# A change to a kernel

A Trainium2 kernel in Tile for eight cores. Each change is traced through the code before it is run; then its result is given, and at the end why.

## The inputs

From the reference program:

~~~python
kernel_name = 'mk_seq_preln_d1_jaxref_r8_476f52'
_drawn_inputs = setup_float32
def setup_float32(seed: int=0):
    np.random.seed(seed)
    _w = jnp.asarray
    def _L0_attn_setup():
        import jax, jax.numpy as jnp
        import numpy as np
        D_MODEL = 256
        GN_EPS = 1e-05
        key = jax.random.key(0)
        ks = jax.random.split(key, 6)
        B, T, D = (4, 256, D_MODEL)
        s = 1.0 / np.sqrt(D)
        return {'x': jax.random.normal(ks[0], (B, T, D), dtype=jnp.float32), 'Wr': jax.random.normal(ks[1], (D, D), dtype=jnp.float32) * s, 'Wk': jax.random.normal(ks[2], (D, D), dtype=jnp.float32) * s, 'Wv': jax.random.normal(ks[3], (D, D), dtype=jnp.float32) * s, 'Wo': jax.random.normal(ks[4], (D, D), dtype=jnp.float32) * s, 'decay': jnp.ones((D,), dtype=jnp.float32) * 0.99, 'gn_weight': jnp.ones((D,), dtype=jnp.float32), 'gn_bias': jnp.zeros((D,), dtype=jnp.float32)}
    _L0_attn_in = _L0_attn_setup()
    def _L0_ffn_setup():
        import jax, jax.numpy as jnp
        import numpy as np
        B, S, D, H = (8, 512, 256, 640)
        def ternarize_weight(w):
            abs_mean = jnp.maximum(jnp.mean(jnp.abs(w)), 1e-05)
            thr = 0.7 * abs_mean
            one = jnp.ones((), dtype=w.dtype)
            q = jnp.where(w > thr, one, jnp.where(w < -thr, -one, jnp.zeros((), dtype=w.dtype)))
            return w + jax.lax.stop_gradient(q * abs_mean - w)
        key = jax.random.key(0)
        k1, k2, k3 = jax.random.split(key, 3)
        x = jax.random.normal(k1, (B, S, D), dtype=jnp.float32)
        w_fc = jax.random.normal(k2, (H, D), dtype=jnp.float32) / np.sqrt(D).astype(np.float32)
        w_proj = jax.random.normal(k3, (D, H), dtype=jnp.float32) / np.sqrt(H).astype(np.float32)
        return {'x': x, 'w_fc': w_fc, 'w_proj': w_proj}
    _L0_ffn_in = _L0_ffn_setup()
    _d = {'L0_attn_x': _L0_attn_in['x'], 'L0_attn_Wr': _L0_attn_in['Wr'], 'L0_attn_Wk': _L0_attn_in['Wk'], 'L0_attn_Wv': _L0_attn_in['Wv'], 'L0_attn_Wo': _L0_attn_in['Wo'], 'L0_attn_decay': _L0_attn_in['decay'], 'L0_attn_gn_weight': _L0_attn_in['gn_weight'], 'L0_attn_gn_bias': _L0_attn_in['gn_bias'], 'L0_ffn_w_fc': _L0_ffn_in['w_fc'], 'L0_ffn_w_proj': _L0_ffn_in['w_proj']}
    _x0 = _d['L0_attn_x']
    _d['L0_attn_x'] = jax.random.normal(jax.random.fold_in(jax.random.key(0), 1), (8, 256, 256), dtype=_x0.dtype)
    del _x0
    return _d
def setup_float32(seed=0):
    import zlib
    import numpy as np
    out = dict(_drawn_inputs(seed))
    spreads = {'L0_attn_decay': (0.9900000095367432, 0.2),
     'L0_attn_gn_weight': (1.0, 0.2),
     'L0_attn_gn_bias': (0.0, 0.1)}
    factors = {}
    for name, (base, spread) in spreads.items():
        noise = np.random.default_rng([zlib.crc32(name.encode()), seed]).standard_normal(out[name].shape)
        drawn = base * np.exp(spread * noise) if base else spread * noise
        out[name] = jnp.asarray(drawn.astype(out[name].dtype))
    for name, factor in factors.items():
        out[name] = (out[name] * factor).astype(out[name].dtype)
    return out
def setup_inputs():
    return {k: jnp.asarray(v).astype(jnp.bfloat16) for k, v in setup_float32(0).items()}
~~~

## The kernel

This version passes the check below.

~~~python
from concourse import mybir
from concourse.libnrt import PhysicalAddress, logical_to_physical_core_id
from concourse.masks import make_identity
from concourse.replica_groups import get_dma_mask_from_physical
BF = mybir.dt.bfloat16
F32 = mybir.dt.float32
ACT = mybir.ActivationFunctionType
ALU = mybir.AluOpType
AX = mybir.AxisListType
STORES = (
    ("sync", 0, 0, 1),
    ("sync", 1, 0, 1),
    ("scalar", 0, 1, 2),
    ("sync", 0, 2, 6),
    ("sync", 0, 6, 8),
    ("scalar", 1, 4, 6),
    ("scalar", 1, 1, 4),
    ("sync", 1, 6, 8),
)
GROUPS = [s[1:] for s in STORES if s[2]]
LN1E10 = 23.025850929940457
LN1E7 = 16.118095550958317
def input_shard_spec():
    ranks = ("core_a", "core_b", "hbm")
    return {
        "L0_attn_x": (ranks, None, None),
        "L0_ffn_w_fc": (ranks, None),
        "L0_ffn_w_proj": (ranks, None),
    }
def route(arm, src_rank):
    root = arm.logical - arm.logical % 8
    src = logical_to_physical_core_id(root + src_rank, arm.node_id_4, trn_type="TRN2")
    dst = logical_to_physical_core_id(root, arm.node_id_4, trn_type="TRN2")
    pa = PhysicalAddress.from_phys(dst, node_id=arm.node_id_4)
    return pa, get_dma_mask_from_physical(src, dst)
def kernel(tc, ins, outs):
    nc = tc.nc
    pid = nc.partition_id()
    out = outs[0]
    V, A, P, T = nc.vector, nc.scalar, nc.gpsimd, nc.tensor
    with tc.sbuf_pool(name="sb", bufs=1) as sb, tc.psum_pool(name="ps", bufs=1) as ps:
        def S(shape, dt, name):
            return sb.tile(shape, dt, name=name)
        def bank(tag, shape, name, dt=F32):
            return ps.tile(shape, dt, name=name, tag=tag)
        every = [S([128, b - a, 256], BF, f"every{n}{a}") for n, a, b in GROUPS]
        res = [S([128, 256], BF, f"res{n}")[:] for n in range(2)]
        mineA = S([128, 2], F32, "mineA")
        everA = S([128, 8, 2], F32, "everA")
        mineF = S([128, 2, 80], BF, "mineF")
        everF = S([128, 2, 8, 80], BF, "everF")
        mineP = S([128, 5, 32], BF, "mineP")
        everP = S([128, 8, 5, 32], BF, "everP")
        with (
            tc.manual_schedule(),
            tc.collective(
                replica_groups=[list(range(8))],
                shared_outs=[everA[:], everF[:], everP[:]] + [e[:] for e in every],
                sems=3 + len(GROUPS),
            ) as cc,
        ):
            def load(name, src, shape, pat, **kw):
                t = S(shape, BF, name)
                nc.sync.dma_start(out=t[:], in_=src.rearrange(pat, **kw) if pat else src)
                return t
            x = load("x", ins["L0_attn_x"][0], [128, 2, 256], "(n p) d -> p n d", p=128)
            wr = load("wr", ins["L0_attn_Wr"], [128, 2, 256], "(n p) d -> p n d", p=128)
            wk = load("wk", ins["L0_attn_Wk"], [128, 2, 256], "(n p) d -> p n d", p=128)
            wv = load("wv", ins["L0_attn_Wv"], [128, 2, 256], "(n p) d -> p n d", p=128)
            dcol = load("dcol", ins["L0_attn_decay"], [128, 2], "(n p) -> p n", p=128)
            wab = S([128, 2, 160], BF, "wab")
            def flatload(queue, i, w):
                queue.dma_start(out=wab[:, i, :], in_=ins["L0_ffn_w_" + w][:, :].flatten().rearrange("(p f) -> p f", p=128))
            flatload(nc.sync, 0, "fc")
            wo = load("wo", ins["L0_attn_Wo"], [128, 2, 256], "(n p) d -> p n d", p=128)
            fc = load("fc", ins["L0_ffn_w_fc"][:, :], [80, 256], None)
            A.preload_act_table_set("natural_log_exp_and_others")
            wide = S([128, 256], BF, "wide")
            V.memset(wide[:], 0.0)
            negb = S([128, 128], BF, "negb")
            V.memset(negb[:], -1.0 / 65536.0)
            posb = S([128, 128], BF, "posb")
            V.memset(posb[:], 1.0 / 65536.0)
            onesw = S([128, 128], F32, "onesw")
            V.memset(onesw[:], 1.0 / 163840.0)
            onec = S([128, 3], BF, "onec")
            for i, c in enumerate((1.0 / 256.0, 1.0, -1.0 / 256.0)):
                V.memset(onec[:, i : i + 1], c)
            ident = S([128, 128], BF, "ident")
            make_identity(nc, ident[:])
            flatload(P, 1, "proj")
            iota = S([128, 256], F32, "iota")
            P.iota(iota[:], pattern=[[-1, 256]], base=0, channel_multiplier=0, allow_small_or_imprecise_dtypes=True)
            pj = S([32, 640], BF, "pj")
            P.dma_start(out=pj[:], in_=ins["L0_ffn_w_proj"][:, :])
            gwc = S([128, 2], BF, "gwc")
            P.dma_start(out=gwc[:], in_=ins["L0_attn_gn_weight"].rearrange("(n p) -> p n", p=128))
            gbc = S([128, 2], BF, "gbc")
            P.dma_start(out=gbc[:], in_=ins["L0_attn_gn_bias"].rearrange("(n p) -> p n", p=128))
            def warm(k, tag, n=128):
                pwarm = bank(tag, [128, 256], "pwarm")
                for _ in range(k):
                    T.matmul(pwarm[:, 0:n], lhsT=ident[:], rhs=wide[:, 0:n], start=True, stop=True)
            st1 = S([128, 2, 6], F32, "st1")
            mv1 = S([128, 2, 2], F32, "mv1")
            lv1 = S([128, 2], F32, "lv1")
            rs1 = S([128, 2], F32, "rs1")
            xn = S([128, 2, 256], BF, "xn")
            du = S([128, 2], F32, "du")
            de = S([128, 2], F32, "de")
            dlg = S([128, 2], F32, "dlg")
            dd = S([128, 2], F32, "dd")
            gg = [S([128, 256], F32, f"gg{m}") for m in range(2)]
            nm1 = S([128, 2], F32, "nm1")
            xnT = S([128, 2, 2, 128], BF, "xnT")
            wkT = S([128, 2, 2, 128], BF, "wkT")
            wvT = S([128, 2, 2, 128], BF, "wvT")
            wrT = S([128, 2, 2, 128], BF, "wrT")
            def flat(t):
                return t[:].rearrange("p a b c -> p (a b) c")
            def transposes(p, blocks):
                for j, b in enumerate(blocks):
                    T.transpose(p[:, j, :], b, ident[:])
            def wblocks(w):
                return [w[:, m, dk * 128 : dk * 128 + 128] for m in range(2) for dk in range(2)]
            def norm(n):
                V.tensor_scalar(out=xn[:, n, :], in0=x[:, n, :], scalar1=mv1[:, n, 0:1], scalar2=rs1[:, n : n + 1], op0=ALU.subtract, op1=ALU.mult)
            for n in range(2):
                V.bn_stats(out=st1[:, n, :], in_=x[:, n, :])
            for n in range(2):
                V.bn_aggr(out=mv1[:, n, :], in_=st1[:, n, :])
            warm(9, "B3")
            pwr = [bank(("B2", "B1")[m], [128, 2, 128], f"pwr{m}", BF) for m in range(2)]
            for m in range(2):
                transposes(pwr[m], wblocks(wr)[2 * m : 2 * m + 2])
            pwk = bank("B3", [128, 4, 128], "pwk", BF)
            transposes(pwk, wblocks(wk))
            pwv = bank("B4", [128, 4, 128], "pwv", BF)
            transposes(pwv, wblocks(wv))
            for n in range(2):
                A.activation(out=lv1[:, n : n + 1], in_=mv1[:, n, 1:2], func=ACT.Ln, bias=1e-5)
            for n in range(2):
                A.activation(out=rs1[:, n : n + 1], in_=lv1[:, n : n + 1], func=ACT.Exp, scale=-0.5)
            P.tensor_scalar(out=nm1[:], in0=mv1[:, :, 0], scalar1=-1.0, scalar2=1.0, op0=ALU.mult, op1=ALU.mult)
            V.tensor_copy(out=wrT[:, 0], in_=pwr[0][:])
            norm(0)
            norm(1)
            V.tensor_reduce(out=mineA[:], in_=wab[:], axis=AX.X, op=ALU.add, apply_absolute_value=True)
            woT = S([128, 2, 256], BF, "woT")
            woG = S([128, 2, 256], BF, "woG")
            xc = S([128, 2, 256], BF, "xc")
            def xcentre(n):
                P.tensor_scalar(out=xc[:, n, :], in0=x[:, n, :], scalar1=1.0, scalar2=nm1[:, n : n + 1], op0=ALU.mult, op1=ALU.add)
            xcentre(0)
            cc.remote_dma_broadcast_einops(everA[:], mineA[:], remote_sem=cc.sems[0], repeat="R p f -> S p R f")
            cc.wait_inc(cc.sems[0], 16, acquire=[everA[:]])
            xcentre(1)
            A.activation(out=du[:], in_=dcol[:], func=ACT.Relu, bias=LN1E7)
            A.copy(out=wrT[:, 1], in_=pwr[1][:])
            A.activation(out=de[:], in_=du[:], func=ACT.Exp, scale=-1.0, bias=LN1E7)
            A.copy(out=wkT[:, 0], in_=pwk[:, 0:2])
            A.activation(out=dlg[:], in_=de[:], func=ACT.Ln, bias=1.0)
            A.copy(out=wkT[:, 1], in_=pwk[:, 2:4])
            pxn = [bank("B5", [128, 2, 128], "pxn0", BF), bank("B6", [128, 2, 128], "pxn1", BF)]
            for n in range(2):
                transposes(pxn[n], [xn[:, n, dk * 128 : dk * 128 + 128] for dk in range(2)])
            V.tensor_copy(out=xnT[:, 0], in_=pxn[0][:])
            V.tensor_copy(out=xnT[:, 1], in_=pxn[1][:])
            V.tensor_copy(out=flat(wvT), in_=pwv[:])
            pwo = [bank(("B7", "B1")[m], [128, 2, 128], f"pwo{m}", BF) for m in range(2)]
            for m in range(2):
                transposes(pwo[m], [wo[:, q, m * 128 : m * 128 + 128] for q in range(2)])
            pws = bank("B0", [128, 2], "pws")
            for m in range(2):
                for q in range(2):
                    T.matmul(pws[:, m : m + 1], lhsT=wo[:, q, m * 128 : m * 128 + 128], rhs=onec[:, 2:3], start=(q == 0), stop=(q == 1))
            A.activation(out=gg[0][:], in_=iota[:], func=ACT.Exp, scale=dlg[:, 0:1], bias=LN1E10)
            A.activation(out=gg[1][:], in_=iota[:], func=ACT.Exp, scale=dlg[:, 1:2], bias=LN1E10)
            A.activation(out=dd[:], in_=dlg[:], func=ACT.Exp, scale=-1.0)
            def project(wT, m, tag, name):
                p = bank(tag, [128, 256], name)
                for dk in range(2):
                    T.matmul(p[:], lhsT=wT[:, m, dk, :], rhs=xnT[:, :, dk, :], start=(dk == 0), stop=(dk == 1))
                return p
            gwf = S([128, 2], F32, "gwf")
            P.tensor_copy(out=gwf[:], in_=gwc[:])
            pk0 = project(wkT, 0, "B2", "pk0")
            pk1 = project(wkT, 1, "B3", "pk1")
            pr0 = project(wrT, 0, "B5", "pr0")
            pv0 = project(wvT, 0, "B4", "pv0")
            pr1 = project(wrT, 1, "B6", "pr1")
            kg = [S([128, 256], F32, f"kg{m}") for m in range(2)]
            kvg = [S([128, 256], F32, f"kvg{m}") for m in range(2)]
            ss = [S([128, 256], BF, f"ss{m}") for m in range(2)]
            r = [S([128, 256], BF, f"r{m}") for m in range(2)]
            o = [S([128, 2, 128], BF, f"o{m}") for m in range(2)]
            def vkg(m, pk):
                V.scalar_tensor_tensor(out=kg[m][:], in0=gg[m][:], scalar=1.0, in1=pk[:], op0=ALU.min, op1=ALU.mult)
            def vkvg(m, pv):
                V.tensor_tensor(out=kvg[m][:], in0=kg[m][:], in1=pv[:], op=ALU.mult)
            def vscan(m):
                V.tensor_tensor_scan(out=ss[m][:], data0=dd[:, m : m + 1].broadcast_to([128, 256]), data1=kvg[m][:], initial=0.0, op0=ALU.mult, op1=ALU.add)
            def vout(m):
                V.tensor_tensor(out=o[m][:], in0=ss[m][:].rearrange("p (n t) -> p n t", n=2), in1=r[m][:].rearrange("p (n t) -> p n t", n=2), op=ALU.mult)
            nwb = S([128, 2], F32, "nwb")
            prs = (pr0, pr1)
            def gate(m, step):
                p = prs[m]
                kw = (dict(func=ACT.Relu, bias=40.0), dict(func=ACT.Exp, scale=-1.0, bias=40.0), dict(func=ACT.Ln, bias=1.0), dict(func=ACT.Exp, scale=-1.0))[step]
                A.activation(out=(r[m] if step == 3 else p)[:], in_=p[:], **kw)
            V.tensor_copy(out=woT[:, 0], in_=pwo[0][:].rearrange("p b c -> p (b c)"))
            A.copy(out=nwb[:], in_=pws[:])
            A.copy(out=woT[:, 1], in_=pwo[1][:].rearrange("p b c -> p (b c)"))
            pv1 = project(wvT, 1, "B7", "pv1")
            pw = bank("B0", [128, 320], "pw", BF)
            for dk in range(2):
                T.transpose(pw[:, dk * 80 : dk * 80 + 80], fc[:, dk * 128 : dk * 128 + 128], ident[0:80, 0:80])
            for h in range(5):
                T.transpose(pw[:, 160 + h * 32 : 160 + h * 32 + 32], pj[:, h * 128 : h * 128 + 128], ident[0:32, 0:32])
            vkg(0, pk0)
            vkg(1, pk1)
            vkvg(0, pv0)
            for m, step in ((0, 0), (0, 1), (1, 0), (0, 2), (1, 1), (0, 3), (1, 2), (1, 3)):
                gate(m, step)
            nwbb = S([128, 2], BF, "nwbb")
            P.tensor_copy(out=nwbb[:], in_=nwb[:])
            nwg = S([128, 2], F32, "nwg")
            P.tensor_tensor(out=nwg[:], in0=nwb[:], in1=gwf[:], op=ALU.mult)
            e4 = S([128, 4, 2], F32, "e4")
            e2 = S([128, 2, 2], F32, "e2")
            e1 = S([128, 2], F32, "e1")
            P.tensor_tensor(out=e4[:], in0=everA[:, 0:4], in1=everA[:, 4:8], op=ALU.add)
            P.tensor_tensor(out=e2[:], in0=e4[:, 0:2], in1=e4[:, 2:4], op=ALU.add)
            P.tensor_tensor(out=e1[:], in0=e2[:, 0], in1=e2[:, 1], op=ALU.add)
            for m in range(2):
                P.tensor_scalar(out=woG[:, m, :], in0=woT[:, m, :], scalar1=gwf[:, m : m + 1], scalar2=nwg[:, m : m + 1], op0=ALU.mult, op1=ALU.add)
            woS = S([128, 2, 256], BF, "woS")
            for m in range(2):
                P.tensor_scalar(out=woS[:, m, :], in0=woT[:, m, :], scalar1=gwf[:, m : m + 1], scalar2=1.0, op0=ALU.mult, op1=ALU.mult)
            thr = S([128, 2], F32, "thr")
            am1 = S([128, 2], F32, "am1")
            neg = [S([128, 160], BF, f"neg{i}") for i in range(2)]
            sc = S([128, 1], F32, "sc")
            ptot = bank("B1", [128, 2], "ptot")
            T.matmul(ptot[:], lhsT=onesw[:], rhs=e1[:], start=True, stop=True)
            pC = bank("B2", [128, 256], "pC")
            for m in range(2):
                T.matmul(pC[:], lhsT=gbc[:, m : m + 1].broadcast_to([128, 128]), rhs=woT[:, m, :], start=(m == 0), stop=(m == 1))
            pxc = [bank(("B4", "B7")[n], [128, 2, 128], f"pxc{n}") for n in range(2)]
            for n in range(2):
                for q in range(2):
                    T.matmul(pxc[n][:, q, :], lhsT=xc[:, n, q * 128 : q * 128 + 128], rhs=ident[:], start=True, stop=False)
                    for m in range(2):
                        gb = gbc[:, m : m + 1].broadcast_to([128, 128])
                        T.matmul(pxc[n][:, q, :], lhsT=woT[:, m, q * 128 : q * 128 + 128], rhs=gb, start=False, stop=False)
                        T.matmul(pxc[n][:, q, :], lhsT=nwbb[:, m : m + 1].broadcast_to([128, 128]), rhs=gb, start=False, stop=(m == 1))
            pB = bank("B5", [128, 256], "pB")
            for m in range(2):
                T.matmul(pB[:], lhsT=negb[:], rhs=woG[:, m, :], start=(m == 0), stop=(m == 1))
            xcT = [S([128, 2, 128], BF, f"xcT{n}") for n in range(2)]
            def negative(i):
                V.tensor_scalar(out=neg[i][:], in0=pw[:, i * 160 : i * 160 + 160], scalar1=-1.0, scalar2=thr[:, i : i + 1], op0=ALU.mult, op1=ALU.is_gt)
            def ternary(i, mine):
                V.scalar_tensor_tensor(out=mine[:].rearrange("p a b -> p (a b)"), in0=pw[:, i * 160 : i * 160 + 160], scalar=thr[:, i : i + 1], in1=neg[i][:], op0=ALU.is_gt, op1=ALU.subtract)
            vkvg(1, pv1)
            vscan(0)
            V.tensor_scalar(out=thr[:], in0=ptot[:], scalar1=1e-5, scalar2=0.7, op0=ALU.max, op1=ALU.mult)
            vscan(1)
            vout(0)
            negative(0)
            vout(1)
            pT = bank("B3", [128, 2, 2, 128], "pT")
            def outproj(m):
                for n in range(2):
                    for q in range(2):
                        T.matmul(pT[:, n, q, :], lhsT=woG[:, m, q * 128 : q * 128 + 128], rhs=o[m][:, n, :], start=(m == 0 and n == 0 and q == 0), stop=False)
            stat = S([128, 2], BF, "stat")
            sq = [S([128, 2, 128], BF, f"sq{m}") for m in range(2)]
            psum = bank("B1", [128, 1], "psum")
            def squares(m):
                with nc.allow_low_precision(reason="128 rounded parts of one sum"):
                    A.activation(out=sq[m][:], in_=o[m][:], func=ACT.Square, accum_out=stat[:, m : m + 1])
            def sums(m):
                for n in range(2):
                    T.matmul(psum[:], lhsT=o[m][:, n, :], rhs=onec[:, 1:2], start=(m == 0 and n == 0), stop=(m == 1 and n == 1))
            cB = S([128, 256], BF, "cB")
            A.copy(out=cB[:], in_=pC[:])
            squares(0)
            squares(1)
            nB = S([128, 256], BF, "nB")
            A.copy(out=nB[:], in_=pB[:])
            A.copy(out=xcT[1][:], in_=pxc[1][:])
            sums(0)
            outproj(0)
            sums(1)
            outproj(1)
            sumb = S([128, 1], BF, "sumb")
            ternary(0, mineF)
            cc.remote_dma_broadcast_einops(everF[:], mineF[:], remote_sem=cc.sems[1], repeat="R p a b -> S p a R b")
            cc.wait_inc(cc.sems[1], 16, acquire=[everF[:]])
            P.tensor_scalar(out=am1[:], in0=thr[:], scalar1=1.0 / 0.7, scalar2=1.0, op0=ALU.mult, op1=ALU.mult)
            P.tensor_scalar(out=sc[:], in0=am1[:, 0:1], scalar1=am1[:, 0:1], scalar2=am1[:, 1:2], op0=ALU.mult, op1=ALU.mult)
            xg = S([128, 2, 256], F32, "xg")
            for n in range(2):
                P.tensor_tensor(out=xg[:, n, :], in0=x[:, n, :], in1=cB[:], op=ALU.add)
            V.tensor_copy(out=sumb[:], in_=psum[:])
            pmu = bank("B1", [128, 2], "pmu")
            T.matmul(pmu[:, 0:1], lhsT=posb[:], rhs=sumb[:], start=True, stop=True)
            T.matmul(pmu[:, 1:2], lhsT=negb[:], rhs=sumb[:], start=True, stop=True)
            pE = bank("B2", [128, 1], "pE")
            for m in range(2):
                T.matmul(pE[:], lhsT=posb[:], rhs=stat[:, m : m + 1], start=(m == 0), stop=(m == 1))
            pO = [bank(("B6", "B5")[n], [128, 256], f"pO{n}") for n in range(2)]
            def tokens(n):
                for m in range(2):
                    T.matmul(pO[n][:], lhsT=o[m][:, n, :], rhs=woS[:, m, :], start=(m == 0), stop=False)
            tokens(0)
            for n in range(2):
                for q in range(2):
                    T.matmul(pT[:, n, q, :], lhsT=nB[:, q * 128 : q * 128 + 128], rhs=sumb[:].broadcast_to([128, 128]), start=False, stop=(n == 1 and q == 1))
            tokens(1)
            V.tensor_copy(out=xcT[0][:], in_=pxc[0][:])
            msq = S([128, 1], F32, "msq")
            V.tensor_scalar(out=msq[:], in0=pmu[:, 0:1], scalar1=pmu[:, 1:2], scalar2=1e-5, op0=ALU.mult, op1=ALU.add)
            nmu = S([128, 1], BF, "nmu")
            V.tensor_copy(out=nmu[:], in_=pmu[:, 1:2])
            negative(1)
            isc = S([128, 1], F32, "isc")
            V.reciprocal(out=isc[:], in_=sc[:])
            ternary(1, mineP)
            cc.remote_dma_broadcast_einops(everP[:], mineP[:], remote_sem=cc.sems[2], repeat="R p a b -> S p R a b")
            cc.wait_inc(cc.sems[2], 16, acquire=[everP[:]])
            lgv = S([128, 1], F32, "lgv")
            std = S([128, 1], F32, "std")
            rstd = S([128, 1], F32, "rstd")
            A.activation(out=lgv[:], in_=pE[:], func=ACT.Ln, bias=msq[:])
            A.activation(out=std[:], in_=lgv[:], func=ACT.Exp, scale=0.5)
            A.activation(out=rstd[:], in_=lgv[:], func=ACT.Exp, scale=-0.5)
            for n in range(2):
                for m in range(2):
                    T.matmul(pO[n][:], lhsT=nmu[:].broadcast_to([128, 128]), rhs=woS[:, m, :], start=False, stop=(m == 1))
            fcT = everF[:].rearrange("p a r b -> p a (r b)")
            y = [S([128, 2, 128], BF, f"y{n}") for n in range(2)]
            ysq = [S([128, 2, 128], BF, f"ysq{n}") for n in range(2)]
            def vy(n):
                V.scalar_tensor_tensor(out=y[n][:], in0=xcT[n][:], scalar=std[:], in1=pT[:, n], op0=ALU.mult, op1=ALU.add)
            vy(0)
            vy(1)
            for n in range(2):
                V.tensor_tensor(out=ysq[n][:], in0=y[n][:], in1=y[n][:], op=ALU.mult)
            ev = S([128, 1], F32, "ev")
            eva = S([128, 1], F32, "eva")
            P.tensor_scalar(out=ev[:], in0=std[:], scalar1=std[:], scalar2=1e-5, op0=ALU.mult, op1=ALU.mult)
            P.tensor_scalar(out=eva[:], in0=ev[:], scalar1=isc[:], scalar2=1.0, op0=ALU.mult, op1=ALU.mult)
            tt = [S([128, 256], BF, f"tt{n}") for n in range(2)]
            x1 = [S([128, 256], F32, f"x1{n}") for n in range(2)]
            for n in range(2):
                A.activation(out=tt[n][:], in_=pO[n][:], func=ACT.Identity, scale=rstd[:])
                P.tensor_tensor(out=x1[n][:], in0=xg[:, n, :], in1=tt[n][:], op=ALU.add)
            chunks = ((0, 2), (2, 2), (4, 1))
            tags = (("B1", "B2", "B4"), ("B7", "B0", "B6"))
            hid = [[S([128, nh, 128], BF, f"hid{n}{h0}") for h0, nh in chunks] for n in range(2)]
            rl = [[S([128, nh, 128], BF, f"rl{n}{h0}") for h0, nh in chunks] for n in range(2)]
            def variances():
                pV = bank("B5", [128, 2], "pV")
                for n in range(2):
                    for q in range(2):
                        T.matmul(pV[:, n : n + 1], lhsT=ysq[n][:, q, :], rhs=onec[:, 0:1], start=(q == 0), stop=(q == 1))
                return pV
            for n in range(2):
                for i, (h0, nh) in enumerate(chunks):
                    if n == 1 and i == 2:
                        pV = variances()
                    p = bank(tags[n][i], [128, nh, 128], f"ph{n}{h0}")
                    for h in range(nh):
                        for dk in range(2):
                            T.matmul(p[:, h, :], lhsT=fcT[:, dk, (h0 + h) * 128 : (h0 + h) * 128 + 128], rhs=y[n][:, dk, :], start=(dk == 0), stop=(dk == 1))
                    A.activation(out=rl[n][i][:], in_=p[:], func=ACT.Relu)
            def square(n, i):
                V.tensor_tensor(out=hid[n][i][:], in0=rl[n][i][:], in1=rl[n][i][:], op=ALU.mult)
            ve2 = S([128, 2], F32, "ve2")
            f2 = S([128, 2], F32, "f2")
            for i in range(3):
                square(0, i)
            V.tensor_scalar(out=ve2[:], in0=pV[:], scalar1=isc[:], scalar2=eva[:], op0=ALU.mult, op1=ALU.add)
            square(1, 0)
            V.reciprocal(out=f2[:], in_=ve2[:])
            square(1, 1)
            square(1, 2)
            for n in range(2):
                pf = bank(("B3", "B1")[n], [128, 256], f"pf{n}")
                order = [(i, h) for i in range(3) for h in range(chunks[i][1])]
                for j, (i, h) in enumerate(order):
                    T.matmul(pf[:], lhsT=hid[n][i][:, h, :], rhs=everP[:, :, chunks[i][0] + h, :], start=(j == 0), stop=(j == 4))
                V.scalar_tensor_tensor(out=res[n], in0=pf[:], scalar=f2[:, n : n + 1], in1=x1[n][:], op0=ALU.mult, op1=ALU.add)
            for arm in tc.SwitchCoreId([mybir.EngineType.Pool]):
                rank = arm.logical % 8
                pa, mask = route(arm, rank)
                if rank:
                    for n in range(2):
                        for g, (m, a, b) in enumerate(GROUPS):
                            if m == n and a <= rank < b:
                                cc.remote_dma(every[g][:, rank - a, :], res[n], remote_sem=cc.sems[3 + g], pid=pa.pnc, routing_id=pa.rid, dma_engine_mask=mask)
                else:
                    cc.wait_entry_barrier(synchronizes=[e[:] for e in every])
                    for g, (n, a, b) in enumerate(GROUPS):
                        inc = sum(route(arm, r)[1].bit_count() for r in range(a, b))
                        cc.wait_inc(cc.sems[3 + g], inc, acquire=[every[g][:]])
        for eng, n, a, b in STORES:
            src = every[GROUPS.index((n, a, b))][:] if a else res[n].rearrange("p (b d) -> p b d", b=1)
            getattr(nc, eng).dma_start(out=out[a:b, n * 128 : n * 128 + 128, :].rearrange("b p d -> p b d"), in_=src, cond=(pid == 0))
~~~

## The check

Each version is built for the chip and then run in the instruction-level simulator with its race detector on. The run must end, and the outputs must be finite and agree with the reference within bounds. A version can fail by a data race, a semaphore race, a deadlock, NaN or inf, wrong values, a read of memory that it has not written, or a refusal by the build. The simulator fills memory that was never written with NaN and refuses most reads of bytes that still belong to an earlier tile. Tile gives a tile its slot at its first write; tiles of one tag take their slots in the order in which the code first writes them, while other ready work may be reordered; a deadlock over slots is found when the kernel is built. The race detector takes semaphore waits and drains, with what follows from them, as order. Queue order serves between TensorE's matmuls and transposes, except in the row-tile case below; on another engine it does not order a compute instruction's write after an earlier compute instruction's read, whatever the distance. It also counts as data races, when nothing orders them, two engines on one PSUM bank and 32-partition quadrant, reads included; two matmuls from different row tiles of one tiling mode into one bank and quadrant; and two Pool instructions in which different Q7 cores both read or both write the same 16 partitions, the cores being counted from each operand's start partition. A wait on an engine's compute instruction covers its earlier compute instructions. Most reads of SBUF or PSUM bytes last written under another tensor's name are refused, padding included.

## Change 1, to the kernel above

~~~diff
--- before.py
+++ after.py
@@ -1,6 +1,5 @@
 from concourse import mybir
 from concourse.libnrt import PhysicalAddress, logical_to_physical_core_id
-from concourse.masks import make_identity
 from concourse.replica_groups import get_dma_mask_from_physical
 BF = mybir.dt.bfloat16
 F32 = mybir.dt.float32
@@ -87,7 +86,9 @@
             for i, c in enumerate((1.0 / 256.0, 1.0, -1.0 / 256.0)):
                 V.memset(onec[:, i : i + 1], c)
             ident = S([128, 128], BF, "ident")
-            make_identity(nc, ident[:])
+            diag = S([128, 128], F32, "diag")
+            P.iota(diag[:], pattern=[[1, 128]], base=0, channel_multiplier=-1, allow_small_or_imprecise_dtypes=True)
+            V.tensor_scalar(out=ident[:], in0=diag[:], scalar1=0.0, scalar2=None, op0=ALU.is_equal)
             flatload(P, 1, "proj")
             iota = S([128, 256], F32, "iota")
             P.iota(iota[:], pattern=[[-1, 256]], base=0, channel_multiplier=0, allow_small_or_imprecise_dtypes=True)
@@ -167,13 +168,6 @@
             V.tensor_copy(out=xnT[:, 0], in_=pxn[0][:])
             V.tensor_copy(out=xnT[:, 1], in_=pxn[1][:])
             V.tensor_copy(out=flat(wvT), in_=pwv[:])
-            pwo = [bank(("B7", "B1")[m], [128, 2, 128], f"pwo{m}", BF) for m in range(2)]
-            for m in range(2):
-                transposes(pwo[m], [wo[:, q, m * 128 : m * 128 + 128] for q in range(2)])
-            pws = bank("B0", [128, 2], "pws")
-            for m in range(2):
-                for q in range(2):
-                    T.matmul(pws[:, m : m + 1], lhsT=wo[:, q, m * 128 : m * 128 + 128], rhs=onec[:, 2:3], start=(q == 0), stop=(q == 1))
             A.activation(out=gg[0][:], in_=iota[:], func=ACT.Exp, scale=dlg[:, 0:1], bias=LN1E10)
             A.activation(out=gg[1][:], in_=iota[:], func=ACT.Exp, scale=dlg[:, 1:2], bias=LN1E10)
             A.activation(out=dd[:], in_=dlg[:], func=ACT.Exp, scale=-1.0)
@@ -184,9 +178,21 @@
                 return p
             gwf = S([128, 2], F32, "gwf")
             P.tensor_copy(out=gwf[:], in_=gwc[:])
-            pk0 = project(wkT, 0, "B2", "pk0")
-            pk1 = project(wkT, 1, "B3", "pk1")
-            pr0 = project(wrT, 0, "B5", "pr0")
+            pwo = [bank(("B7", "B1")[m], [128, 2, 128], f"pwo{m}", BF) for m in range(2)]
+            def wotransposes(m):
+                transposes(pwo[m], [wo[:, q, m * 128 : m * 128 + 128] for q in range(2)])
+            wotransposes(0)
+            early = ((wkT, 0, "B2", "pk0"), (wkT, 1, "B3", "pk1"), (wrT, 0, "B5", "pr0"))
+            pk0, pk1, pr0 = [bank(tag, [128, 256], name) for _, _, tag, name in early]
+            for n in range(2):
+                for p, (wT, m, _, _) in zip((pk0, pk1, pr0), early):
+                    for dk in range(2):
+                        T.matmul(p[:, n * 128 : n * 128 + 128], lhsT=wT[:, m, dk, :], rhs=xnT[:, n, dk, :], start=(dk == 0), stop=(dk == 1))
+            wotransposes(1)
+            pws = bank("B0", [128, 2], "pws")
+            for m in range(2):
+                for q in range(2):
+                    T.matmul(pws[:, m : m + 1], lhsT=wo[:, q, m * 128 : m * 128 + 128], rhs=onec[:, 2:3], start=(q == 0), stop=(q == 1))
             pv0 = project(wvT, 0, "B4", "pv0")
             pr1 = project(wrT, 1, "B6", "pr1")
             kg = [S([128, 256], F32, f"kg{m}") for m in range(2)]
@@ -209,6 +215,7 @@
                 kw = (dict(func=ACT.Relu, bias=40.0), dict(func=ACT.Exp, scale=-1.0, bias=40.0), dict(func=ACT.Ln, bias=1.0), dict(func=ACT.Exp, scale=-1.0))[step]
                 A.activation(out=(r[m] if step == 3 else p)[:], in_=p[:], **kw)
             V.tensor_copy(out=woT[:, 0], in_=pwo[0][:].rearrange("p b c -> p (b c)"))
+            gate(0, 0)
             A.copy(out=nwb[:], in_=pws[:])
             A.copy(out=woT[:, 1], in_=pwo[1][:].rearrange("p b c -> p (b c)"))
             pv1 = project(wvT, 1, "B7", "pv1")
@@ -220,7 +227,7 @@
             vkg(0, pk0)
             vkg(1, pk1)
             vkvg(0, pv0)
-            for m, step in ((0, 0), (0, 1), (1, 0), (0, 2), (1, 1), (0, 3), (1, 2), (1, 3)):
+            for m, step in ((0, 1), (1, 0), (0, 2), (1, 1), (0, 3), (1, 2), (1, 3)):
                 gate(m, step)
             nwbb = S([128, 2], BF, "nwbb")
             P.tensor_copy(out=nwbb[:], in_=nwb[:])
@@ -239,6 +246,8 @@
                 P.tensor_scalar(out=woS[:, m, :], in0=woT[:, m, :], scalar1=gwf[:, m : m + 1], scalar2=1.0, op0=ALU.mult, op1=ALU.mult)
             thr = S([128, 2], F32, "thr")
             am1 = S([128, 2], F32, "am1")
+            nthr = S([128, 2], F32, "nthr")
+            under = S([128, 160], F32, "under")
             neg = [S([128, 160], BF, f"neg{i}") for i in range(2)]
             sc = S([128, 1], F32, "sc")
             ptot = bank("B1", [128, 2], "ptot")
@@ -259,12 +268,18 @@
                 T.matmul(pB[:], lhsT=negb[:], rhs=woG[:, m, :], start=(m == 0), stop=(m == 1))
             xcT = [S([128, 2, 128], BF, f"xcT{n}") for n in range(2)]
             def negative(i):
-                V.tensor_scalar(out=neg[i][:], in0=pw[:, i * 160 : i * 160 + 160], scalar1=-1.0, scalar2=thr[:, i : i + 1], op0=ALU.mult, op1=ALU.is_gt)
+                w = pw[:, i * 160 : i * 160 + 160]
+                if i == 0:
+                    A.activation(out=under[:], in_=w, func=ACT.Relu, scale=-1.0, bias=nthr[:, 0:1])
+                    A.activation(out=neg[0][:], in_=under[:], func=ACT.Sign)
+                else:
+                    V.tensor_scalar(out=neg[i][:], in0=w, scalar1=-1.0, scalar2=thr[:, i : i + 1], op0=ALU.mult, op1=ALU.is_gt)
             def ternary(i, mine):
                 V.scalar_tensor_tensor(out=mine[:].rearrange("p a b -> p (a b)"), in0=pw[:, i * 160 : i * 160 + 160], scalar=thr[:, i : i + 1], in1=neg[i][:], op0=ALU.is_gt, op1=ALU.subtract)
             vkvg(1, pv1)
             vscan(0)
             V.tensor_scalar(out=thr[:], in0=ptot[:], scalar1=1e-5, scalar2=0.7, op0=ALU.max, op1=ALU.mult)
+            P.tensor_scalar(out=nthr[:], in0=thr[:], scalar1=-1.0, scalar2=1.0, op0=ALU.mult, op1=ALU.mult)
             vscan(1)
             vout(0)
             negative(0)
@@ -283,13 +298,10 @@
             def sums(m):
                 for n in range(2):
                     T.matmul(psum[:], lhsT=o[m][:, n, :], rhs=onec[:, 1:2], start=(m == 0 and n == 0), stop=(m == 1 and n == 1))
-            cB = S([128, 256], BF, "cB")
-            A.copy(out=cB[:], in_=pC[:])
             squares(0)
             squares(1)
             nB = S([128, 256], BF, "nB")
             A.copy(out=nB[:], in_=pB[:])
-            A.copy(out=xcT[1][:], in_=pxc[1][:])
             sums(0)
             outproj(0)
             sums(1)
@@ -300,9 +312,6 @@
             cc.wait_inc(cc.sems[1], 16, acquire=[everF[:]])
             P.tensor_scalar(out=am1[:], in0=thr[:], scalar1=1.0 / 0.7, scalar2=1.0, op0=ALU.mult, op1=ALU.mult)
             P.tensor_scalar(out=sc[:], in0=am1[:, 0:1], scalar1=am1[:, 0:1], scalar2=am1[:, 1:2], op0=ALU.mult, op1=ALU.mult)
-            xg = S([128, 2, 256], F32, "xg")
-            for n in range(2):
-                P.tensor_tensor(out=xg[:, n, :], in0=x[:, n, :], in1=cB[:], op=ALU.add)
             V.tensor_copy(out=sumb[:], in_=psum[:])
             pmu = bank("B1", [128, 2], "pmu")
             T.matmul(pmu[:, 0:1], lhsT=posb[:], rhs=sumb[:], start=True, stop=True)
@@ -336,6 +345,9 @@
             A.activation(out=lgv[:], in_=pE[:], func=ACT.Ln, bias=msq[:])
             A.activation(out=std[:], in_=lgv[:], func=ACT.Exp, scale=0.5)
             A.activation(out=rstd[:], in_=lgv[:], func=ACT.Exp, scale=-0.5)
+            A.copy(out=xcT[1][:], in_=pxc[1][:])
+            cB = S([128, 256], BF, "cB")
+            A.copy(out=cB[:], in_=pC[:])
             for n in range(2):
                 for m in range(2):
                     T.matmul(pO[n][:], lhsT=nmu[:].broadcast_to([128, 128]), rhs=woS[:, m, :], start=False, stop=(m == 1))
@@ -354,8 +366,10 @@
             P.tensor_scalar(out=eva[:], in0=ev[:], scalar1=isc[:], scalar2=1.0, op0=ALU.mult, op1=ALU.mult)
             tt = [S([128, 256], BF, f"tt{n}") for n in range(2)]
             x1 = [S([128, 256], F32, f"x1{n}") for n in range(2)]
+            xg = S([128, 2, 256], F32, "xg")
             for n in range(2):
                 A.activation(out=tt[n][:], in_=pO[n][:], func=ACT.Identity, scale=rstd[:])
+                P.tensor_tensor(out=xg[:, n, :], in0=x[:, n, :], in1=cB[:], op=ALU.add)
                 P.tensor_tensor(out=x1[n][:], in0=xg[:, n, :], in1=tt[n][:], op=ALU.add)
             chunks = ((0, 2), (2, 2), (4, 1))
             tags = (("B1", "B2", "B4"), ("B7", "B0", "B6"))
~~~

### Trace

Step 1. The hunks in order.
- `make_identity` goes. `diag` (F32, 512 bytes a partition) is filled by a Pool iota, and `ident` by a Vector `is_equal`.
- `pwo` (B7, B1) and `pws` (B0) move past the gamma activations. `pk0`, `pk1`, `pr0` (B2, B3, B5) are computed in 128-column halves between the two `wo` transposes.
- `gate(0, 0)` moves ahead of the `nwb` copy and leaves the later loop.
- `nthr` and `under` are new. `negative(0)` becomes two ScalarE activations.
- The copy `pC` (B2) to `cB` and the copy `pxc[1]` (B7) to `xcT[1]` move behind `rstd`. `xg` moves beside `x1`.

Step 2. Identity. The pattern `[[1, 128]]` with `channel_multiplier=-1` gives j - p. Row 0 holds 0..127, row 64 holds -64..63, row 127 holds -127..0. Each row has one zero, at j = p, so `is_equal` with 0.0 gives 1 there and 0 elsewhere. The values are small integers, exact in fp32. Both operands are in SBUF, legal for Pool and Vector. `ident` is fully written before `warm` reads it.

Step 3. Does splitting the projections damage accumulation? For n=0, `pk0[:, 0:128]` gets dk=0 with start and dk=1 with stop. `pk1` and `pr0` follow in other banks. Then n=1 starts on `pk0[:, 128:256]`. By the Trainium skill's PSUM page, a start clears the written-bits of the whole bank but no data. The n=0 group is already finished, so nothing adds to it again. `rhs=xnT[:, n, dk, :]` is 128 by 128, and the two halves cover what `xnT[:, :, dk, :]` did. The values are unchanged.

Step 4. Slots for these. B2 passes from `pwr0` to `pk0` after `wrT[:, 0]` is copied. B3 passes from `pwk` to `pk1` after both `wkT` copies. B5 passes from `pxn0` to `pr0` after `xnT[:, 0]`. B7 is first used by `pwo[0]`. B1 passes from `pwr1` to `pwo[1]` after `wrT[:, 1]`. Every one of these readers stands earlier in the code, and none depends on the projections. These transitions make progress.

Step 5. `gate(0, 0)` reads and writes `pr0`, complete by then. It precedes the reads of `pws` and `pwo[1]` on ScalarE, and TensorE does not need those copies to finish `pr0`. The remaining loop holds steps (0,1) through (1,3) in order, so no step is repeated or lost.

Step 6. The new negative test. `nthr` is -thr, and `under` is relu(-w - thr), positive exactly when w < -thr. `Sign` of it is 1 or 0, matching the former `is_gt` for finite values. The bias is `nthr[:, 0:1]`, a [128,1] SBUF operand, and `pw` is a legal ScalarE read. `thr` is written on Vector, `nthr` on Pool after it, and `negative(0)` comes later. Pool work ahead of `nthr` feeds `ptot` through `e1` and waits on no output of `negative`. `neg[0]` is written before `ternary(0, mineF)` reads it. Whether `Sign` shares the preloaded set is not printed; the skill says the back end places a load where one is needed.

Step 7. `xcT[1]`. `pxc[1]` holds B7 until its copy. The next B7 tile is `ph10`, first written in the hidden loop after `vy(1)`, which itself reads `xcT[1]`. The copy comes before both, so this move only lengthens a lifetime.

Step 8. `cB`. The B2 tiles in code order are `pwr0`, `pk0`, `pC`, `pE`, `ph00`. Before the change, `A.copy(out=cB[:], in_=pC[:])` stood before `squares(0)`, hence before `pE`. Now the order is:
- `T.matmul(pE[:], lhsT=posb[:], rhs=stat[:, m : m + 1], ...)`
- `A.activation(out=lgv[:], in_=pE[:], func=ACT.Ln, bias=msq[:])`
- `std`, `rstd`, `A.copy(out=xcT[1][:], ...)`
- `A.copy(out=cB[:], in_=pC[:])`

The pool has `bufs=1`, so `pE` needs the slot that `pC` holds. `pC` is released only after its last accessor, now the moved copy. Can `pE` land elsewhere? Its tag is `"B2"` alone, and all eight tags B0 to B7 are one bank each, so no spare slot exists.

Step 9. Can that copy run first? On ScalarE it stands behind `lgv`, and `lgv` reads `pE`. So `pE` waits for `cB`, `cB` stands behind `lgv`, and `lgv` waits for `pE`. The cycle breaks only if the ScalarE copy is moved ahead of `lgv`. The body is under `tc.manual_schedule()`, whose name says that the written order per engine is kept. Its body is not printed; were ready work free to pass, the copy would be issued early and nothing would hang.

Step 10. Does the passing code already contain a late reader that resolves this? `pxc[1]` takes B7 in code before `vkvg(1, pv1)`, the last reader of `pv1`, is written. That reader is on Vector, behind `vkg` and `vkvg(0)`, none of which needs `pxc[1]`. TensorE stalls while Vector proceeds, with each engine's own order kept. So that case shows waits across engines being resolved, not a reorder inside one queue. The `cB` case needs the latter.

Step 11. `xg`. Pool now adds `x` and `cB` just before each `x1[n]`. Both operands are in SBUF, and `xg[:, n, :]` is written before it is read. Pool follows ScalarE here, and no ScalarE instruction up to `cB` waits for `xg`. The three remote broadcasts keep their semaphores 0, 1 and 2 with 16 each, and no removed block carried a wait.

Step 12. Weighing. The values are preserved in every hunk, and no new read lacks a writer. The one fault found is the ring over B2: `pE` needs the slot of `pC`, whose last reader is queued behind the reader of `pE`. With engine order kept it is certain on every run and would be found at build as a slot deadlock. The remaining doubt is whether the scheduler may lift the ready `cB` copy over `lgv`. The forecast is a deadlock.

Verdict before the run: it deadlocks (chance of passing: 17 in 100).

### Result

The version deadlocked.

~~~text
concourse.bass_interp.DeadlockException: Deadlock detected!
Tile pE_412 (needed by I-413, InstMatmult from kernel.py::321) is waiting for a slot of tag 'B2' of pool 'ps' (bufs=1); all of that tag's slots are held by pC_342.
If the tiles on a line above must be live at the same time, raise bufs= for their tag or give some of them another tag.
Core 0, ins I-414, InstMatmult from kernel.py::321 deadlocked waiting for instruction I-413, InstMatmult from kernel.py::321 to start in instruction I-414
Core 0, ins I-417, InstMatmult from kernel.py::325 deadlocked waiting for instruction I-414, InstMatmult from kernel.py::321 to start in instruction I-417
Core 0, ins I-418, InstMatmult from kernel.py::325 deadlocked waiting for instruction I-417, InstMatmult from kernel.py::325 to start in instruction I-418
Core 0, ins I-419, InstMatmult from kernel.py::329 deadlocked waiting for instruction I-418, InstMatmult from kernel.py::325 to start in instruction I-419
Core 0, ins I-420, InstMatmult from kernel.py::329 deadlocked waiting for instruction I-419, InstMatmult from kernel.py::329 to start in instruction I-420
Core 0, ins I-421, InstMatmult from kernel.py::329 deadlocked waiting for instruction I-420, InstMatmult from kernel.py::329 to start in instruction I-421
Core 0, ins I-422, InstMatmult from kernel.py::329 deadlocked waiting for instruction I-419, InstMatmult from kernels/tile_own_0
~~~

## Trying a fix

Steps 8 and 9 found this ring: pE_412 (I-413) waits for tag 'B2', held by pC_342. A repair must put the `cB` copy ahead of `lgv` on ScalarE. Directly ahead keeps it as late as the slot allows; the `xcT[1]` copy can stay behind `rstd`.

~~~diff
--- before.py
+++ after.py
@@ -343,10 +343,10 @@
             std = S([128, 1], F32, "std")
             rstd = S([128, 1], F32, "rstd")
+            cB = S([128, 256], BF, "cB")
+            A.copy(out=cB[:], in_=pC[:])
             A.activation(out=lgv[:], in_=pE[:], func=ACT.Ln, bias=msq[:])
             A.activation(out=std[:], in_=lgv[:], func=ACT.Exp, scale=0.5)
             A.activation(out=rstd[:], in_=lgv[:], func=ACT.Exp, scale=-0.5)
             A.copy(out=xcT[1][:], in_=pxc[1][:])
-            cB = S([128, 256], BF, "cB")
-            A.copy(out=cB[:], in_=pC[:])
             for n in range(2):
                 for m in range(2):
~~~

The copy now depends only on `pC` and on earlier ScalarE work that needs no `pE`, so it frees B2 and `pE` can start. No tile or byte is added. `pxc[1]` still leaves B7 before `ph10`. The deadlock may have hidden a fault in the `Sign` test or in the new identity; both read as correct, so a pass is likely. Chance of passing: 89 in 100.

The patched version passed the check.

The run confirms that the ring is gone and that the `Sign` test and the new identity pass together; the patched version was not run on a chip. The patch cures the fault but gives up the place of the `cB` copy behind `rstd`: `pE` and `lgv` still wait for it. The "must put" before the patch is too strong: by the code, `pE` on tag `"B4"` would break the ring too, since the `xcT[0]` copy needs no `pE`.

## Why change 1 failed

A tile of a tag with one slot can be first written only after the last reader of the tile before it. That reader must therefore not stand, in its own engine's order, behind an instruction that needs the new tile. The limit comes from `bufs=1` on the pool `ps`. In the kernel before the change the `cB` copy stood before `squares(0)`, ahead of the reader of `pE`.

On a chip. The build stops while the instructions are being ordered, so no program exists and nothing reaches a chip.

The trace in hindsight. Steps 8 and 9 decided it. Two statements are false. Step 8 lists the B2 tiles as "`pwr0`, `pk0`, `pC`, `pE`, `ph00`"; `tags[0]` is `("B1", "B2", "B4")`, so `ph00` takes B1 and the B2 tile is `ph02`. The ring does not use that entry. Step 9 says "The cycle breaks only if the ScalarE copy is moved ahead of `lgv`"; another tag for `pE` would break it as well. The deadlock settles Step 9's open doubt: the `cB` copy was not lifted over `lgv`. The patched version bears out Step 12, which found one fault and no other.

To carry over. When the last read of a tile whose tag has one slot is moved later under `tc.manual_schedule()`, list the tiles of its tag in code order and check that the read does not now stand, on its own engine, behind an instruction that needs the tag's next tile, directly or through other instructions.
